# A change to a kernel

A Trainium2 kernel in raw Bass. Each change is traced through the code before it is run; then its result is given, and at the end why.

## The inputs

From the reference program:

~~~python
kernel_name = 'mk_flamingo_gated_d2_seqx_r4_3807a4'
~~~

The reference program's inputs, by name, type and shape:

~~~text
x: float32 [16, 256, 256]
ctx_1024: float32 [16, 256, 256]
g_xattn: float32 [2]
g_ffn: float32 [2]
L0_xattn_Wq: float32 [256, 256]
L0_xattn_bq: float32 [256]
L0_xattn_Wk: float32 [256, 256]
L0_xattn_bk: float32 [256]
L0_xattn_Wv: float32 [256, 256]
L0_xattn_bv: float32 [256]
L0_xattn_Wo: float32 [256, 256]
L0_xattn_bo: float32 [256]
L0_ffn_gate_w: float32 [8, 256]
L0_ffn_w1: float32 [8, 256, 896]
L0_ffn_w2: float32 [8, 896, 256]
L0_ffn_w3: float32 [8, 256, 896]
L1_xattn_Wq: float32 [256, 256]
L1_xattn_bq: float32 [256]
L1_xattn_Wk: float32 [256, 256]
L1_xattn_bk: float32 [256]
L1_xattn_Wv: float32 [256, 256]
L1_xattn_bv: float32 [256]
L1_xattn_Wo: float32 [256, 256]
L1_xattn_bo: float32 [256]
L1_ffn_router_weight: float32 [16, 256]
L1_ffn_e_bias: float32 [16]
L1_ffn_gate_w: float32 [16, 128, 256]
L1_ffn_up_w: float32 [16, 128, 256]
L1_ffn_down_w: float32 [16, 256, 128]
L1_ffn_sh_gate_w: float32 [256, 256]
L1_ffn_sh_up_w: float32 [256, 256]
L1_ffn_sh_down_w: float32 [256, 256]
~~~

## The kernel

This version passes the check below. Parts that the changes do not touch are left out, as marked.

~~~python
import math
from contextlib import ExitStack
import numpy as np
import concourse.bass as bass
from concourse import mybir
F32 = mybir.dt.float32
I32 = mybir.dt.int32
F16 = mybir.dt.float16
U32 = mybir.dt.uint32
ACT = mybir.ActivationFunctionType
ALU = mybir.AluOpType
AX = mybir.AxisListType
P = 128
D = 256
KT = D // P
B, S = 16, 256
TT = S // P
NT = B * TT
CAP = 80
RT = 8
RG = NT // RT
H, DH = 16, 16
SLOT = 32
# ... lines 24 to 28 left out
EXPERT_ROWS = 8 * B * CAP
NB = 4
ROUTE_PLACE = {10: (0, 4), 14: (1, 4), 17: (2, 5)}
ROUTE_SCATTER1 = {11: (0, 0), 12: (0, 8), 13: (0, 16), 14: (0, 24), 15: (1, 0), 16: (1, 8), 17: (1, 16), 18: (1, 24)}
# ... lines 33 to 41 stand in the diff
    sem = nc.alloc_semaphore
    waited = sem("waited")
    def hold(eng, counter, value):
        eng.wait_ge(counter, value)
# ... lines 46 to 58 left out
    gidx = sb("gather_row", [P, NT, 2], U32)
    gw = sb("gather_weight", [P, NT, 2], F32)
# ... lines 61 to 63 left out
    def weights_of(L, alloc):
        return [alloc(f"a{L}_{name}", [P, 2, KT, D], F16) for name in ("wk", "wq", "wv", "wo")] + \
            [alloc(f"a{L}_{name}", [P, D], F16) for name in ("bk", "bq", "bo")]
# ... lines 67 to 72 left out
    expert_out = nc.dram_tensor("expert_out", (EXPERT_ROWS, D), F32, kind="Internal").ap()
# ... lines 74 to 90 left out
    buffers_set = sem("a_buffers_set")
# ... lines 92 to 96 left out
    got = [sem(f"g_gathered{u}") for u in range(NB)]
    combined, seq_stats = sem("g_combined"), sem("g_stats")
# ... lines 99 to 107 left out
    SCALE_STEPS = 12
    PAIR_STEPS = 16
    E0, F0 = 8, 896
# ... lines 111 to 113 left out
    disp = nc.dram_tensor("dispatched", (E0 * ROWS0, D), F32, kind="Internal").ap()
# ... lines 115 to 118 left out
    w_load = rb("w_load", [P, 3, WP0], F32)
# ... lines 120 to 122 left out
    r_gate_w = rb("router", [P, KT, E0], F32)
    r_tri = rb("tri", [P, 2, P], F16)
    r_iota = rb("iota", [P, E0], F32)
    r_base = rb("seq_base", [P, NT], F32)
    r_lg = rb("logits", [P, RT, E0], F32)
# ... lines 128 to 159 left out
    def row_stats(dve, L, m):
        if L == 0:
            dve.wait_ge(x_loaded[m >= 2], 16 if m < 2 else 32)
        else:
            dve.wait_ge(combined, 4 * m + 4)
        if L or m:
            dve.wait_ge(seq_stats, 4 * (B * L + m))
        for t in range(TT):
            nc.vector.bn_stats(stats[:, t, :], x[:, m * TT + t, :]).then_inc(seq_stats, 1)
    def mean_and_var(dve, L, m):
        dve.wait_ge(seq_stats, 4 * (B * L + m) + 2)
        for t in range(TT):
            nc.vector.bn_aggr(mv[:, m * TT + t, :], stats[:, t, :]).then_inc(seq_stats, 1)
    def scale_step(dve, L, group, k):
        first, end = SCALE_GROUPS[group]
        if L or group or k:
            dve.wait_ge(in_scaled, SCALE_STEPS * (len(SCALE_GROUPS) * L + group) + k)
        if k == 0:
            dve.wait_ge(seq_stats, 4 * (B * L + end))
        scale_ops(nc.vector, slice(first * TT, end * TT), k).then_inc(in_scaled, 1)
# ... lines 180 to 247 left out
    def route_positions(pe, n, bank):
        by = r_msk[:, :, :].rearrange("p (b t) e -> p t b e", t=TT)
        half = RT // TT * E0
# ... lines 251 to 258 left out
    def route_choose(dve, n, bank, part):
        V = nc.vector
        if part == 0:
            logits = psum[:, bank, 0:RT * E0].rearrange("p (t e) -> p t e", e=E0)
            dve.wait_ge(lg_done, n + 1)
            link(dve, V.tensor_reduce(r_mx[:, :], logits, AX.X, ALU.max))
            V.tensor_tensor(r_lg[:, :, :], logits, r_mx[:, :].unsqueeze(2).broadcast_to([P, RT, E0]),
                            ALU.subtract).then_inc(sh_ready, 1)
        if part == 1:
            dve.wait_ge(ex_ready, n + 1)
            link(dve, V.tensor_reduce(r_rs[:, :], r_pr[:, :, :], AX.X, ALU.add))
            link(dve, V.reciprocal(r_rs[:, :], r_rs[:, :]))
            link(dve, V.tensor_tensor(r_pr[:, :, :], r_pr[:, :, :], r_rs[:, :].unsqueeze(2).broadcast_to([P, RT, E0]),
# ... lines 272 to 281 left out
        if part == 4:
            for k in range(2):
                last = V.tensor_tensor(r_oh[:, k, :, :], r_iota[:, :].unsqueeze(1).broadcast_to([P, RT, E0]),
                                       r_tf[:, :, k:k + 1].broadcast_to([P, RT, E0]), ALU.is_equal)
            link(dve, last)
            V.tensor_tensor(r_msk[:, :, :], r_oh[:, 0, :, :], r_oh[:, 1, :, :], ALU.add).then_inc(m_ready, 1)
            for k in range(2):
                V.tensor_tensor(r_tmp[:, 1, k, :, :], r_oh[:, k, :, :], r_pr[:, :, :], ALU.mult)
    def route_place(dve, n, bank, part):
        V = nc.vector
        here = slice(n * RT, (n + 1) * RT)
        if part == 0:
            dve.wait_ge(pos_done, n + 1)
            for k in range(2):
                last = V.tensor_tensor(r_tmp[:, 0, k, :, :].rearrange("p (b t) e -> p t b e", t=TT),
                                       r_oh[:, k, :, :].rearrange("p (b t) e -> p t b e", t=TT),
                                       psum[:, bank, 0:RT * E0].rearrange("p (t b e) -> p t b e", t=TT, e=E0),
# ... lines 299 to 301 left out
            link(dve, V.tensor_reduce(r_pk[:, :, :, :].rearrange("p a k t -> p (a k t)"),
                                      r_tmp[:, :, :, :, :].rearrange("p a k t e -> p (a k t) e"), AX.X, ALU.add))
        if part == 1:
            V.tensor_scalar(r_keep[:, :, :], r_pk[:, 0, :, :], float(CAP), None, ALU.is_le)
            link(dve, V.scalar_tensor_tensor(r_row[:, :, :], r_tf[:, :, :].rearrange("p t k -> p k t"), float(ROWS0),
                                             r_pk[:, 0, :, :], ALU.mult, ALU.add))
            link(dve, V.tensor_tensor(r_row[:, :, :], r_row[:, :, :],
                                      r_base[:, here].unsqueeze(1).broadcast_to([P, 2, RT]), ALU.add))
            link(dve, V.tensor_scalar(r_far[:, :, :], r_keep[:, :, :], -float(1 << 20), float(1 << 20),
                                      ALU.mult, ALU.add))
            V.tensor_tensor(r_sidx[:, :, here], r_row[:, :, :], r_far[:, :, :], ALU.add).then_inc(idx_ready, 1)
        if part == 2:
            V.tensor_tensor(gidx[:, here, :].rearrange("p t k -> p k t"), r_row[:, :, :], r_keep[:, :, :], ALU.mult)
            link(dve, V.tensor_tensor(r_pk[:, 1, :, :], r_pk[:, 1, :, :], r_keep[:, :, :], ALU.mult))
            link(dve, V.tensor_scalar(gw[:, here, :].rearrange("p t k -> p k t"), r_pk[:, 1, :, :],
                                      gate[:, 1:2], None, ALU.mult))
    def route_scatter(pool, n, j):
# ... lines 319 to 325 left out
        pool.indirect_dma_start(disp, bass.IndirectOffsetOnAxis(ap=r_sidx[:, k, n * RT + t:n * RT + t + 1], axis=0),
                                r_xhl[:, n % 3, t, :, :].rearrange("p s d -> p (s d)").bitcast(F32), None,
                                bounds_check=E0 * ROWS0 - 1, oob_is_err=False).then_inc(sent[n % 2], 16)
    def set_buffers(pool, L, v, kT2, qT2, half):
        pool.memset(v[:, :, :, :, DH:SLOT], 1.0)
        pool.memset(kT2[:, :, :, DH:SLOT], 0.0)
        last = pool.memset(qT2[:, :, :, :, DH:SLOT], 0.0)
        if L == 0:
# ... lines 334 to 340 stand in the diff
            pool.memset(kT2[:, 1, :, DH + 1:DH + 3], 1.0)
            for u in range(3):
                pool.memset(qT2[:, u, 0, :, DH + 1:DH + 2], soft)
                pool.memset(qT2[:, u, 0, :, DH + 2:DH + 3], exact - soft)
            nc.gpsimd.affine_select(half[:, :], half[:, :], [[1, P]], ALU.is_ge, 0.5, base=0, channel_multiplier=-1)
    def setup(v, kT2, qT2, half, later):
# ... lines 347 to 349 left out
        raw = [w_load[:, :, :].rearrange("p m w -> p (m w)")[:, 0:8 * KT * D].rearrange("p (i k n) -> p i k n", i=4, k=KT),
# ... lines 351 to 368 left out
        with nc.Block() as block:
            @block.sync
            def _(sp):
                sp.dma_start(graw[:, :], a["gates"]).then_inc(consts_loaded, 16)
                sp.dma_start(ident32[:, :], a["ident"]).then_inc(consts_loaded, 16)
                for L in range(2):
                    counter = weights_in[L]
                    for i, k in enumerate(("bk", "bq")):
                        sp.dma_start(bcols[L][:, i, :], a[f"L{L}_{k}"]).then_inc(counter, 16)
                    for p0 in (0, SLOT):
                        sp.dma_start(brows[L][p0:p0 + 1, :], a[f"L{L}_bo"]).then_inc(counter, 16)
                    sp.dma_start(bvcs[L][:, :], a[f"L{L}_bv"]).then_inc(counter, 16)
                    for i, k in enumerate(("wk", "wq", "wv", "wo")):
                        width = 2 * D if i < 2 else D
                        sp.dma_start(raw[L][:, i, :, 0:width], a[f"L{L}_{k}"].rearrange("p k n -> p k n")).then_inc(counter, 16)
                    if L == 0:
                        sp.dma_start(x[:, 0:2 * TT, :], x_dram[:, 0:2 * TT, :]).then_inc(x_loaded[0], 16)
                sp.dma_start(masks[:, 0:2 * P], a["L1_masks"][:, 2:4, :].rearrange("p a n -> p (a n)"))\
                  .then_inc(weights_in[1], 16)
                sp.dma_start(masks[:, 2 * P:3 * P], a["L1_masks"][:, 2, :]).then_inc(weights_in[1], 16)
                sp.dma_start(key_masks[:, 0:2 * P], a["L1_masks"][:, 0:2, :].rearrange("p a n -> p (a n)"))\
                  .then_inc(weights_in[1], 16)
                sp.dma_start(key_masks[:, 2 * P:3 * P], a["L1_masks"][:, 0, :]).then_inc(weights_in[1], 16)
                sp.dma_start(rope_in[:, 0, :], a["cos"]).then_inc(weights_in[1], 16)
                sp.dma_start(rope_in[:, 1, :], a["sin"]).then_inc(weights_in[1], 16)
                for first, end in ((2, 8), (8, 16)):
                    sp.dma_start(x[:, first * TT:end * TT, :], x_dram[:, first * TT:end * TT, :]).then_inc(x_loaded[1], 16)
                for dst, k in ((r_gate_w[:, :, :], "L0_router"), (r_tri[:, :, :], "tri"), (r_iota[:, :], "iota"),
                               (r_base[:, :], "seq_base")):
                    sp.dma_start(dst, a[k][:, 0:E0] if k == "iota" else a[k]).then_inc(r_ready, 16)
            @block.gpsimd
            def _(pool):
                for L in range(2):
                    for t in layer_weights[L][4:7]:
                        pool.memset(t[:, :], 0.0)
                    pool.memset(bvrs[L][:, :, :], 1.0)
                pool.memset(ones[:, :], 1.0).then_inc(b_set, 1)
                pool.memset(r_xT[:, :, :], 0.0).then_inc(zero_set, 1)
                pool.wait_ge(b_set, 1)
                for L in range(2):
                    pool.wait_ge(weights_in[L], WEIGHTS_IN[L])
                    for c in range(KT):
                        last = pool.tensor_scalar(bvrs[L][:, c, :], bvrs[L][:, c, :], bvcs[L][:, c:c + 1], None, ALU.mult)
                    last.then_inc(bv_rep, 1)
                    if L == 0:
                        set_buffers(pool, 0, v, kT2, qT2, half)
            @block.tensor
            def _(pe):
                for L in range(2):
                    pe.wait_ge(b_rep, L + 1)
                    pe.wait_ge(consts_loaded, 32)
                    for i in range(2):
                        for g in range(G):
                            last = nc.tensor.transpose(psum[:, 4 * L + 2 + i, g * P:(g + 1) * P], breps[L][:, i, g, :],
                                                       ident32[:, :])
                    last.then_inc(b_T, 1)
                    pe.wait_ge(bv_rep, L + 1)
                    pe.wait_ge(w_sc, L + 1)
                    for c in range(KT):
                        last = nc.tensor.matmul(psum[:, 4 * L, 0:D], bvrs[L][:, c, :], raw[L][:, 3, c, 0:D], start=c == 0,
                                                stop=c == KT - 1)
                    last.then_inc(bo_mm, 1)
                for i in range(2):
                    for t in range(TT):
                        last = nc.tensor.transpose(psum[:, 5, (i * TT + t) * P:(i * TT + t + 1) * P],
                                                   rope_in[:, i, t * P:(t + 1) * P], ident32[:, :])
                last.then_inc(r_T, 1)
            @block.scalar
            def _(act):
                A = nc.scalar.activation
                act.wait_ge(consts_loaded, 32)
                A(gate[:, :], graw[:, :], ACT.Tanh).then_inc(gate_set, 1)
                A(ident16[:, :], ident32[:, :], ACT.Copy)
                for L in range(2):
                    bk, bq, bo = layer_weights[L][4:7]
                    act.wait_ge(weights_in[L], WEIGHTS_IN[L])
                    A(breps[L][:, :, :, :], bcols[L][:, :, :].unsqueeze(3).broadcast_to([P, 2, G, P]), ACT.Copy)\
                        .then_inc(b_rep, 1)
                    for i in range(4):
                        if i == 3:
                            act.wait_ge(w_sc, L + 1)
                        dst = split(L, i)[:, 0]
                        if i < 2:
                            for c in range(KT):
                                last = A(dst[:, c], heads16(L, i)[:, c], ACT.Copy)
                            last.then_inc(w_hi, 1)
                        else:
                            A(dst, raw[L][:, i, :, 0:D], ACT.Copy).then_inc(w_hi, 1)
                    act.wait_ge(b_set, 1)
                    act.wait_ge(b_T, L + 1)
                    for i, t in enumerate((bk, bq)):
                        A(by_head(bhis[L][:, i, :]), bias_rows(L, i), ACT.Copy)
                        A(by_head(t[0:1, :]), bias_rows(L, i)[0:1], ACT.Copy)
                    act.wait_ge(bo_sum, L + 1)
                    A(bo[0:1, :], brows[L][0:1, :], ACT.Copy)
                    A(bhis[L][SLOT:SLOT + 1, 2, :], brows[L][SLOT:SLOT + 1, :], ACT.Copy).then_inc(b_hi, 1)
                act.wait_ge(r_T, 1)
                for i, t in enumerate((cos, sin)):
                    A(t[:, :, :], psum[:, 5, i * 2 * P:(i + 1) * 2 * P].rearrange("p (t n) -> p t n", t=TT)[:, :, 0:DH],
                      ACT.Copy)
            @block.vector
            def _(dve):
# ... lines 471 to 506 left out
    QT = 4
# ... lines 508 to 510 left out
    rows_ready, te_ready, r1_chain, ld1 = sem("r1_rows_ready"), sem("r1_tile_experts"), sem("r1_chain"), sem("r1_loaded")
    sent1 = [sem(f"r1_sent{b}") for b in range(RG)]
    r1 = {}
    def open_route1():
        for name, shape, dt in (("halves", [P, 2, RT, 2, D], F16), ("gather_weight", [P, NT, K1], F32),
# ... lines 516 to 530 left out
            r1[name] = r1_stack.enter_context(nc.sbuf_tensor("r1_" + name, shape, dt))
# ... lines 532 to 536 left out
    def route1_tables(dve):
        V, iota = nc.vector, r1["iota"]
        dve.wait_ge(ld1, 80)
        V.tensor_tensor(r1["up_to"][:, :, :], iota[:, :].unsqueeze(1).broadcast_to([P, E1, E1]),
                        iota[:, :].unsqueeze(2).broadcast_to([P, E1, E1]), ALU.is_le)
        V.tensor_scalar(r1["filled"][:, :], iota[:, 0:RT], float(P), None, ALU.mult)
        for t in range(QT):
            V.memset(r1["digit"][:, t:t + 1], float(E1 ** t))
        for c in range(TILES1 // E1):
            last = V.tensor_scalar(r1["tile_no"][:, c * E1:(c + 1) * E1], iota[:, :], float(c * E1), None, ALU.add)
        link1(dve, last)
    def route1_choose(dve, n, part):
# ... lines 549 to 557 left out
            link1(dve, V.tensor_tensor(sc[:, :, :], s, r1["e_bias"][:, :].unsqueeze(1).broadcast_to([P, RT, E1]), ALU.add))
# ... lines 559 to 566 left out
        if part == 1:
# ... lines 568 to 575 left out
            link1(dve, V.tensor_reduce(rank[:, :, :], gt[:, :, :, :], AX.X, ALU.add))
            link1(dve, V.tensor_scalar(rank[:, :, :], rank[:, :, :], 1.5, None, ALU.is_lt))
        if part == 2:
# ... lines 579 to 581 left out
            link1(dve, V.tensor_scalar(sc[:, :, :], sc[:, :, :], 0.0, None, ALU.add))
# ... lines 583 to 589 left out
        if part == 4:
            link1(dve, V.tensor_copy(tf[:, :, :], ti[:, :, 0:K1]))
            link1(dve, V.tensor_tensor(oh[:, :, :, :],
                                       r1["iota"][:, :].unsqueeze(1).unsqueeze(1).broadcast_to([P, RT, K1, E1]),
                                       tf[:, :, :].unsqueeze(3).broadcast_to([P, RT, K1, E1]), ALU.is_equal))
            link1(dve, V.tensor_reduce(r1["chosen"][:, :, :], oh[:, :, :, :].rearrange("p t k e -> p t e k"), AX.X, ALU.add))
            V.tensor_copy(r1["chosen16"][:, :, :], r1["chosen"][:, :, :]).then_inc(m1_ready, 1)
    def route1_place(dve, n, part):
        V = nc.vector
        here = slice(n * RT, (n + 1) * RT)
        pos, tiles, end, first, erow = r1["positions"], r1["tiles"], r1["end"], r1["first"], r1["expert_row"]
        pick, oh, tw, den, tef = r1["picked"], r1["one_hot"], r1["weight"], r1["sum"], r1["tile_f"]
        if part == 0:
# ... lines 603 to 605 left out
            link1(dve, V.tensor_reduce(tiles[:, :], r1["begun"][:, :, :], AX.X, ALU.add))
            link1(dve, V.tensor_tensor(r1["part"][:, :, :], r1["up_to"][:, :, :],
                                       tiles[:, :].unsqueeze(1).broadcast_to([P, E1, E1]), ALU.mult))
            link1(dve, V.tensor_reduce(end[:, :], r1["part"][:, :, :], AX.X, ALU.add))
            link1(dve, V.tensor_tensor(first[:, :], end[:, :], tiles[:, :], ALU.subtract))
        if part == 1:
            link1(dve, V.scalar_tensor_tensor(erow[:, :, :], first[:, :].unsqueeze(1).broadcast_to([P, RT, E1]), float(P),
                                              pos[:, 0:RT * E1].rearrange("p (t e) -> p t e", e=E1), ALU.mult, ALU.add))
            link1(dve, V.tensor_tensor(pick[:, :, :, :], oh[:, :, :, :],
                                       erow[:, :, :].unsqueeze(2).broadcast_to([P, RT, K1, E1]), ALU.mult))
            link1(dve, V.tensor_reduce(r1["row"][:, :, :], pick[:, :, :, :], AX.X, ALU.add))
            V.tensor_scalar(r1["routed_row"][:, here, :], r1["row"][:, :, :], -1.0, None, ALU.add).then_inc(rows_ready, 1)
        if part == 2:
            link1(dve, V.tensor_tensor(r1["past"][:, :, :], end[:, :].unsqueeze(1).broadcast_to([P, TILES1, E1]),
                                       r1["tile_no"][:, :].unsqueeze(2).broadcast_to([P, TILES1, E1]), ALU.is_le))
            link1(dve, V.tensor_reduce(tef[:, :], r1["past"][:, :, :], AX.X, ALU.add))
        if part == 3:
# ... lines 623 to 626 left out
            link1(dve, V.tensor_reduce(r1["packed"][:, :], by_group, AX.X, ALU.add))
# ... lines 628 to 630 left out
        if part == 4:
            link1(dve, V.tensor_reduce(tw[:, :, :], pick[:, :, :, :], AX.X, ALU.add))
            link1(dve, V.tensor_reduce(den[:, :], tw[:, :, :], AX.X, ALU.add))
            link1(dve, V.tensor_scalar(den[:, :], den[:, :], 1e-20, None, ALU.add))
# ... lines 635 to 638 left out
    def route1_logits(pe, xT, bank):
        for t in range(RT):
            for c in range(KT):
                last = nc.tensor.matmul(psum[:, bank, t * E1:(t + 1) * E1], xT[:, c, t * P:(t + 1) * P],
                                        r1["router"][:, c, :], start=c == 0, stop=c == KT - 1)
        return last
    def route1_positions(pe, n, bank):
        pe.wait_ge(m1_ready, n + 1)
        mm, tri, msk = nc.tensor.matmul, r1["tri"], r1["chosen16"]
        pos = psum[:, bank, 128:256]
        mm(pos, tri[:, 0, :], msk[:, :, :].rearrange("p t e -> p (t e)"), start=True, stop=False)
        for s in range(1, RT):
            mm(pos[:, s * E1:], tri[:, 1, :], msk[:, 0:RT - s, :].rearrange("p t e -> p (t e)"),
               start=False, stop=s == RT - 1)
        for t in range(RT):
            last = mm(psum[:, bank, 256:256 + E1], tri[:, 1, :], msk[:, t, :], start=t == 0, stop=t == RT - 1)
# ... lines 655 to 658 left out
        nc.scalar.activation(r1["positions"][:, :], psum[:, bank, 128:128 + RT * E1 + E1], ACT.Copy).then_inc(pos1_out, 1)
    def route1_scatter(pool, n, j, halves):
        t, k = j // K1, j % K1
# ... lines 662 to 667 stand in the diff
            return stack.enter_context(nc.sbuf_tensor(f"a{L}_{name}", shape, dt))
        causal_band = L == 1
        SPAN = 3 * P if causal_band else 2 * S
# ... lines 671 to 676 left out
        kT2 = sb("kT2", [P, TT, H, SLOT], F16)
        qT1 = sb("qT1", [P, TT, H, SLOT], F16)
        qT2 = sb("qT2", [P, 3, TT, H, SLOT], F16)
# ... lines 680 to 689 left out
        stt = sb("row_stats", [P, TT, 6], F32)
# ... lines 691 to 697 left out
            rows_xT[1] = sb("rows_xT32", [P, KT, RT * P], F32)
            row_halves[1] = r1["halves"]
        else:
# ... lines 701 to 747 stand in the diff
            if 0 <= m < B:
                value = (m if name in rope_only else B * L + m) * PER[name] + k + 1
                if waited_for.get((eng, name), 0) < value:
# ... lines 751 to 771 left out
        with nc.Block() as block:
            @block.sync
            def _(sp):
# ... lines 775 to 784 left out
                def slots_of_k(m):
# ... lines 786 to 788 left out
                    to_slots(m, kT2, K2, "k2")
                def half_of_q2(m, k):
# ... lines 791 to 796 left out
                    for t in range(TT):
                        sp.dma_start_transpose(Q2[:, 2 * k:2 * k + 2, t * P:(t + 1) * P],
                                               qT2[:, m % 3, t, k * 8:(k + 1) * 8, :].rearrange("p h r -> p (h r)"))\
# ... lines 800 to 806 stand in the diff
                    if 0 <= i:
                        half_of_q2(i, 1)
                    if causal_band and 0 <= i + 2 < B:
# ... lines 810 to 826 left out
            @block.tensor
            def _(pe):
# ... lines 829 to 933 left out
                def route(i, s):
# ... lines 935 to 942 left out
                    if s == 2 and i % 4 == 0 and 0 <= i // 4 - 2 < (2 if L else 3):
# ... lines 944 to 946 left out
                        if L:
                            pe.wait_ge(xT_out, B + 4 * (n + 1))
                            pe.wait_ge(ld1, 80)
# ... lines 950 to 1019 left out
            def _(act):
# ... lines 1021 to 1053 left out
                def norm(m):
                    need(act, "tx", m - 2)
                    group = [first <= m < end for first, end in SCALE_GROUPS].index(True)
                    act.wait_ge(in_scaled, SCALE_STEPS * (len(SCALE_GROUPS) * L + group + 1))
# ... lines 1058 to 1124 left out
            @block.gpsimd
            def _(pool):
# ... lines 1127 to 1133 left out
                kslots = [t.rearrange("p t h r -> p (t h) r") for t in (kT1, kT2)]
# ... lines 1135 to 1139 left out
                def lower_q(m):
                    need(pool, "qh", m)
                    need_slots(pool, "q1", m - 1)
                    first = qT1[:, :, :, :].rearrange("p t h r -> p (t h) r")
                    pool.tensor_tensor(first[:, :, DH:SLOT], qf[:, :, :].rearrange("p t (h d) -> p (t h) d", d=DH),
                                       first[:, :, 0:DH], ALU.subtract).then_inc(asem["ql"], 1)
                def sums(m, f_, r_, rot, ready):
                    need(pool, rot, m)
                    pool.tensor_tensor(f_[:, :, :], f_[:, :, :], r_[:, :, :], ALU.add).then_inc(asem[ready], 1)
# ... lines 1149 to 1152 left out
                def route(i, s):
# ... lines 1154 to 1158 left out
                    if L and i in ROUTE_SCATTER1:
                        n, j = ROUTE_SCATTER1[i]
                        if j + s == 0:
# ... lines 1162 to 1167 stand in the diff
                            mask(i, s)
                        route(i, s)
                        newton(i, s)
# ... lines 1171 to 1179 stand in the diff
                        if x3 and causal_band:
                            if s == 5:
                                sums(i + 3, qf, qr, "qrot", "qf")
# ... lines 1183 to 1186 left out
            @block.vector
            def _(dve):
                V = nc.vector
                def maximum(m, s):
# ... lines 1191 to 1198 left out
                    else:
                        last = V.tensor_reduce(qT2[:, m % 3, :, h0:h0 + 2, DH].rearrange("p t h -> p h t"),
                                               MX.rearrange("p h (t k) -> p h t k", t=TT), AX.X, ALU.max, negate=True)
                    last.then_inc(asem["max"], 1)
                    if causal_band and s % 4 == 3:
                        half = slice(s // 4 * 8, s // 4 * 8 + 8)
                        need(dve, "max", m, s)
                        V.tensor_copy(qT2[:, m % 3, 0, half, DH], bmax[:, half, 0])
                        V.tensor_tensor(qT2[:, m % 3, 1, half, DH], bmax[:, half, 1], bmax[:, half, 2], ALU.min)\
# ... lines 1208 to 1233 left out
                     .then_inc(asem["on"], 1)
                bank_of = {b_: psum[:, b_, :].rearrange("p (a d) -> p a d", d=DH) for b_ in (4, 5)}
                slots = {k: t[:, :, :, :].rearrange("p t h r -> p (t h) r")
# ... lines 1237 to 1242 stand in the diff
                        route_place(dve, *ROUTE_PLACE[i], s - 3)
                    if L and 0 <= n < 2 and 4 <= 8 * (i % 4) + s < 9:
                        route1_choose(dve, n, 8 * (i % 4) + s - 4)
                    if L and 0 <= n < 2 and 20 <= 8 * (i % 4) + s < 25:
                        route1_place(dve, n, 8 * (i % 4) + s - 20)
                for i in range(-3, B + 3):
                    for s in range(8):
                        x3, x1 = 0 <= i + 3 < B, 0 <= i + 1 < B
                        o1, o2, o3 = 0 <= i - 1 < B, 0 <= i - 2 < B, 0 <= i - 3 < B
                        if s == 3 and o2:
                            need(dve, "y", i - 2)
                            both = x[:, (i - 2) * TT:(i - 1) * TT, :]
                            V.tensor_tensor(both, psum[:, 7, :].rearrange("p (t d) -> p t d", t=TT), both, ALU.add)\
# ... lines 1256 to 1291 left out
                            V.tensor_tensor(slots["k2"][:, :, 0:DH], bank_of[5], slots["k1"][:, :, 0:DH],
                                            ALU.subtract).then_inc(asem["kl"], 1)
                        route(i, s)
# ... lines 1295 to 1314 stand in the diff
        stack.close()
    x_in = [sem(f"f_x_in{u}") for u in range(3)]
    h_done, s_done, g_done = sem("f_h_done"), sem("f_silu"), sem("f_gated")
# ... lines 1318 to 1320 left out
    def moe0():
        FT = F0 // P
        CH = 256
        NC = ROWS0 // CH
        CT = CH // P
        STEPS = E0 * NC
        eo = expert_out
# ... lines 1328 to 1330 left out
        XB, HB, YB = 3, 4, 2
        wl = w_load
        wh = fb("w_halves", [P, 2, 2, 3, WP0], F16)
        xT = fb("xT", [P, XB, 2 * KT, CH], F16)
        hsb = fb("silu", [P, 2, CH], F32)
        hp = fb("hidden", [P, 2, CH], F32)
        hT = fb("hiddenT", [P, 2, FT, CH], F16)
        y = fb("y", [P, YB, CT, D], F32)
        ZR = 6
# ... lines 1340 to 1345 stand in the diff
        eh = fb("experts1_halves", [P, 2, 2, WE1], F16)
        e_in = [sem(f"m0f_experts1_in{u}") for u in range(2)]
        e_sent = [sem(f"m0f_experts1_sent{u}") for u in range(2)]
        e_hi, e_lo = sem("m0f_experts1_hi"), sem("m0f_experts1_lo")
        w_lo = sem("m0f_w_lo")
        d_done = sem("m0f_down_done")
        y_out = sem("m0f_y_out")
        y_sent = [sem(f"m0f_y_sent{u}") for u in range(YB)]
        zeroed = sem("m0f_zeroed")
        LAST = STEPS * FT
        with nc.Block() as block:
            @block.sync
            def _(sp):
                def weights(e):
                    sp.wait_ge(w_lo, 3 * e) if e else None
                    for m in range(3):
                        sp.dma_start(wl[:, m, :], w_dram[m][e, :, :]).then_inc(w_loaded, 16)
                def load(q):
                    if q >= XB:
                        sp.wait_ge(h_done, (q - XB + 1) * FT)
                    if q < RG:
                        sp.wait_ge(sent[q % 2], 256 * (q // 2 + 1))
                    for t in range(CT):
                        r0 = q * CH + t * P
# ... lines 1370 to 1380 left out
                for q in range(STEPS):
                    if q % NC == 0 and q // NC + 1 < E0:
                        weights(q // NC + 1)
# ... lines 1384 to 1392 left out
            @block.gpsimd
            def _(pool):
                route_lower(pool, 0, 14)
                route_lower(pool, 0, 15)
                for j in range(12, 2 * RT):
                    route_scatter(pool, 1, j)
                for n in (2, 3):
                    for j in range(2 * RT):
                        route_scatter(pool, n, j)
                pool.memset(zeros[:, :, :], 0.0).then_inc(zero_set, 1)
                pool.wait_ge(zero_set, 2)
                for q in range(STEPS):
                    if q < RG * PIECES:
                        r0 = q % PIECES * P * ZR
                        pool.dma_start(routed[q // PIECES][r0:r0 + P * ZR, :].rearrange("(p t) d -> p t d", p=P),
                                       zeros[:, :, :]).then_inc(zeroed, 16)
# ... lines 1409 to 1414 stand in the diff
            @block.tensor
            def _(pe):
                mm = nc.tensor.matmul
                def hidden(v):
                    q, f_ = v // FT, v % FT
                    u = q // NC % 2
                    if f_ == 0:
                        pe.wait_ge(x_in[q % XB], 16 * CT * (q // XB + 1))
                        pe.wait_ge(w_lo, 3 * (q // NC + 1))
                    if v >= HB:
                        pe.wait_ge(g_done, v - HB + 1)
                    for m in range(2):
                        k = 0
                        for d_ in range(KT):
                            for ws_, xs_ in ((0, 0), (0, 1), (1, 0)):
                                last = mm(psum[:, v % HB, m * CH:(m + 1) * CH],
# ... lines 1431 to 1433 left out
                    last.then_inc(h_done, 1)
                def down(v):
                    q, f_ = v // FT, v % FT
                    u = q // NC % 2
# ... lines 1438 to 1442 left out
                    for t in range(CT):
                        k = 0
                        for hs_, ws_ in ((0, 0), (0, 1), (1, 0)):
                            last = mm(psum[:, 4 + 2 * (q % 2) + t, 0:D], hT[:, hs_, f_, t * P:(t + 1) * P],
                                      wh[:, u, ws_, 2, f_ * D:(f_ + 1) * D],
                                      start=f_ == 0 and k == 0, stop=f_ == FT - 1 and k == 2)
# ... lines 1449 to 1459 left out
            @block.scalar
            def _(act):
                A = nc.scalar.activation
                def weights(e, m):
                    act.wait_ge(w_loaded, (e + 1) * 48)
                    if e >= 2:
                        act.wait_ge(d_done, (e - 1) * NC * FT)
# ... lines 1467 to 1482 left out
                for v in range(LAST):
                    if v % (2 * FT) == FT + 4 and 0 < v // (2 * FT) <= E1:
                        split_next_layer(v // (2 * FT) - 1)
                    act.wait_ge(h_done, v + 1)
                    if v >= 2:
                        act.wait_ge(g_done, v - 1)
                    A(hsb[:, v % 2, :], psum[:, v % HB, 0:CH], ACT.Silu).then_inc(s_done, 1)
                    act.wait_ge(g_done, v + 1)
                    if v >= FT:
                        act.wait_ge(d_done, v - FT + 1)
                    A(hT[:, 0, v % FT, :], hp[:, v % 2, :], ACT.Copy).then_inc(hh, 1)
                    if v % (NC * FT) in (FT, 2 * FT, 3 * FT) and v // (NC * FT) + 1 < E0:
                        weights(v // (NC * FT) + 1, v % (NC * FT) // FT - 1)
            @block.vector
            def _(dve):
                V = nc.vector
                def weights(e, m):
                    dve.wait_ge(w_hi, e * 3 + m + 1)
                    V.tensor_tensor(wh[:, e % 2, 1, m, :], wl[:, m, :], wh[:, e % 2, 0, m, :],
                                    ALU.subtract).then_inc(w_lo, 1)
                def take(q):
                    dve.wait_ge(d_done, (q + 1) * FT)
                    if q >= YB:
                        dve.wait_ge(y_sent[q % YB], 16 * (q // YB))
                    bank = 4 + 2 * (q % 2)
                    V.tensor_copy(y[:, q % YB, :, :], psum[:, bank:bank + CT, 0:D]).then_inc(y_out, 1)
# ... lines 1509 to 1520 left out
                for v in range(LAST):
                    if v % (2 * FT) == FT + 5 and 0 < v // (2 * FT) <= E1:
                        split_next_layer(v // (2 * FT) - 1)
# ... lines 1524 to 1526 left out
                    V.tensor_tensor(hp[:, v % 2, :], psum[:, v % HB, CH:2 * CH], hsb[:, v % 2, :], ALU.mult)\
                     .then_inc(g_done, 1)
                    dve.wait_ge(hh, v + 1)
                    V.tensor_tensor(hT[:, 1, v % FT, :], hp[:, v % 2, :], hT[:, 0, v % FT, :], ALU.subtract)\
# ... lines 1531 to 1536 stand in the diff
        f.close()
        r0_stack.close()
    def moe1():
        NE = E1 + 2
        WE = (2 * KT + 2) * P
        CH = QT * P
# ... lines 1543 to 1549 left out
        XB, YB, GB = 3, 3, 4
# ... lines 1551 to 1556 left out
        gw, rows, te = r1["gather_weight"], r1["routed_row"], r1["tile_expert"]
        def halves(n):
            return r1["halves"][:, n] if n < 2 else later_halves[:, n - 2]
        hsb = sb("silu", [P, 2, CH], F32)
        hp = sb("hidden", [P, 2, CH], F32)
        hm = sb("hidden_halves", [P, 2, 2, CH], F16)
        hT = sb("hiddenT", [P, 2, 2, CH], F16)
        xd = sb("rowsT", [P, XB, 2 * KT, CH], F16)
        y = sb("y", [P, YB, QT, D], F32)
        with nc.sbuf_tensor("m1_xn", [P, RT, D], F32) as xn, nc.sbuf_tensor("m1_xT32", [P, KT, RT * P], F32) as xT:
            pass
        yb = sb("gathered", [P, GB, K1, D], F32)
# ... lines 1569 to 1574 left out
        y_sent = [sem(f"m1_y_sent{u}") for u in range(YB)]
# ... lines 1576 to 1578 left out
        GOT0 = 64 * (B // NB)
        SCALED = 2 * PAIR_STEPS * (B // 2)
        PIECES_AT = {3: 0}
        PER_GROUP = 4
        PACED = (("scatter", 2, 0), ("scatter", 3, 10), ("gather", 0, 18), ("gather", 1, 28), ("gather", 2, 40))
# ... lines 1584 to 1599 left out
        with nc.Block() as block:
            @block.sync
            def _(sp):
                sp.dma_start(wh[:, :, E1:NE, :], w16[:, :, E1:NE, :]).then_inc(w_in[0], 16)
                def load(l):
                    u = l % XB
                    if l >= XB:
                        sp.wait_ge(h_done, H0 + last_unit(l - XB) + 1)
# ... lines 1608 to 1620 left out
                def store(r):
                    sp.wait_ge(y_out, 2 * (L0 + r + 1))
                    r0 = r % GROUPS * CH
                    sp.dma_start(eo[r // GROUPS][r0:r0 + CH, :].rearrange("(t p) d -> p t d", p=P), y[:, r % YB, :, :])\
                      .then_inc(y_sent[r % YB], 16)
# ... lines 1626 to 1647 left out
            def _(pool):
                def scatter(b, first, end):
                    if first == 0:
                        pool.wait_ge(rows_ready, b + 1)
                        pool.wait_ge(x_lo, 2 * (b - 1))
                    for j in range(first, end):
                        route1_scatter(pool, b, j, halves(b))
                def gather(b, first, end):
                    if b == 0 and first == 0:
                        pool.wait_ge(x_lo, 4)
                        pool.wait_ge(lg_done, 2)
                    if first == 0:
                        for u in range(YB):
                            pool.wait_ge(y_sent[u], 16 * (b + 1) * GROUPS // YB)
                    for j in range(first, end):
                        t, k = j // K1, j % K1
                        nt = b * RT + t
                        if nt >= GB and k == 0:
                            pool.wait_ge(used, 2 * K1 * ((nt - GB) // 2 + 1))
                        pool.indirect_dma_start(
                            yb[:, nt % GB, k, :], None, eo[b],
                            bass.IndirectOffsetOnAxis(ap=rows[:, nt, k:k + 1], axis=0)).then_inc(got[nt % GB], 16)
                OPS = RT * K1
                for r in range(NR):
                    pool.wait_ge(h_done, H0 + U0 + r)
                    for what, b, begin in PACED:
                        first, end = (r - begin) * PER_GROUP, (r - begin + 1) * PER_GROUP
                        if 0 <= first < OPS:
                            what_of = scatter if what == "scatter" else gather
                            what_of(b, first, min(end, OPS))
                gather(3, 0, OPS)
            @block.tensor
            def _(pe):
# ... lines 1681 to 1705 left out
                def shared_hidden(j, i):
# ... lines 1707 to 1719 left out
                    last.then_inc(h_done, 1)
# ... lines 1721 to 1741 left out
                def routed_hidden(r, half, experts):
# ... lines 1743 to 1756 left out
                    if half:
                        last.then_inc(h_done, 1)
# ... lines 1759 to 1822 left out
            def _(act):
# ... lines 1824 to 1834 left out
                def take(n, k):
# ... lines 1836 to 1839 left out
                    A(xT[:, c, half * CH:(half + 1) * CH], psum[:, 4, :], ACT.Copy).then_inc(xT_out, 1)
# ... lines 1841 to 1851 left out
                def silu(q):
                    act.wait_ge(h_done, H0 + q + 1)
# ... lines 1854 to 1867 left out
                def evict(r):
                    for half in range(2):
                        act.wait_ge(y_done, 2 * (L0 + r) + half + 1)
                        if half == 0 and r >= YB:
                            act.wait_ge(y_sent[r % YB], 16 * (r // YB))
# ... lines 1873 to 1930 left out
            def _(dve):
# ... lines 1932 to 1952 left out
                def combine(pair):
                    for t in range(2):
                        nt = 2 * pair + t
                        dve.wait_ge(got[nt % GB], GOT0 + 16 * K1 * (nt // GB + 1))
                    for k in range(K1):
                        for t in range(2):
                            nt = 2 * pair + t
                            V.scalar_tensor_tensor(x[:, nt, :], yb[:, nt % GB, k, :], gw[:, nt, k:k + 1], x[:, nt, :],
                                                   ALU.mult, ALU.add).then_inc(used, 1)
                        dve.wait_ge(used, 2 * K1 * pair + 2 * (k + 1))
# ... lines 1963 to 2073 left out
    for L in range(2):
# ... lines 2075 to 2093 left out
    for L in range(2):
# ... lines 2095 to 2127 left out
~~~

## The check

Each version is built for the chip and then run in the instruction-level simulator with its race detector on. The run must end, and the outputs must be finite and agree with the reference within bounds. A version can fail by a data race, a semaphore race, a deadlock, NaN or inf, wrong values, a read of memory that it has not written, or a refusal by the build. The simulator fills memory that was never written with NaN and refuses most reads of bytes that still belong to an earlier tile.

## Change 1, to the kernel above

~~~diff
--- before.py
+++ after.py
@@ -33,9 +33,11 @@
 ROUTED_SEQS = (14, 8)
 ROUTE_SCATTER = {11: (0, 0), 12: (0, 4), 13: (0, 8), 14: (0, 12), 15: (1, 0), 16: (1, 4), 17: (1, 8)}
 SCALE_GROUPS = ((0, 2), (2, 4), (4, 8), (8, 12), (12, 16))
-GATHER_AT = {-3: (2, 3), -2: (4, 5), -1: (6, 7), 0: (8,), 1: (9,), 2: (10,), 3: (11,), 4: (12,), 5: (13,), 6: (14,), 7: (15,)}
-COMBINE_AT = {-2: (2, 3), -1: (4, 5), 0: (6, 7), 1: (8,), 2: (9,), 3: (10,), 4: (11,), 5: (12,), 6: (13,), 7: (14,), 8: (15,)}
-SCALE_AT = {-2: (1, 4, 6), 0: (2, 4, 6), 4: (3, 2, 3), 8: (4, 2, 3)}
+GATHER_AT = {-3: (4, 5), -2: (6, 7), -1: (8,), 0: (9,), 1: (10,), 2: (11,), 3: (12,), 4: (13,), 5: (14,), 6: (15,)}
+COMBINE_AT = {0: {-2: (2, 3), -1: (4, 5), 0: (6, 7), 1: (8,), 2: (9,), 3: (10,), 4: (11,), 5: (12,), 6: (13,), 7: (14,), 8: (15,)},
+              1: {-2: (4, 5), -1: (6, 7), 0: (8,), 1: (9,), 2: (10,), 3: (11,), 4: (12,), 5: (13,), 6: (14,), 7: (15,)}}
+SCALE_AT = {0: {-2: (1, 4, 6), 0: (2, 4, 6), 4: (3, 2, 3), 8: (4, 2, 3)},
+            1: {-3: (1, 0, 6), 0: (2, 2, 6), 4: (3, 2, 3), 8: (4, 2, 3)}}
 def flamingo_kernel(nc, a, out):
     def sb(name, shape, dt):
         return nc.alloc_sbuf_tensor(name, shape, dt)
@@ -334,7 +336,9 @@
             last = pool.memset(half[:, :], 1.0)
         last.then_inc(buffers_set, 1)
         pool.wait_ge(buffers_set, L + 1)
-        pool.memset(kT2[:, :, :, DH:DH + 1], 1.0)
+        last = pool.memset(kT2[:, :, :, DH:DH + 1], 1.0)
+        if L:
+            last.then_inc(buffers_set, 1)
         if L == 0:
             exact = math.sqrt(DH) * math.log(0.5)
             soft = float(np.float16(exact))
@@ -662,6 +666,21 @@
         pool.indirect_dma_start(routed[n], bass.IndirectOffsetOnAxis(ap=r1["routed_row"][:, n * RT + t, k:k + 1], axis=0),
                                 halves[:, t, :, :].rearrange("p s d -> p (s d)"), None,
                                 bounds_check=ROUTED - 1, oob_is_err=False).then_inc(sent1[n], 16)
+    def gather(pool, yb, m, t, k, rows=EXPERT_ROWS):
+        if m >= NB and t == 0 and k == 0:
+            pool.wait_ge(combined, 4 * (m - NB + 1))
+        pool.indirect_dma_start(yb[:, m % NB, t, k, :], None, expert_out[0:rows, :],
+                                bass.IndirectOffsetOnAxis(ap=gidx[:, m * TT + t, k:k + 1], axis=0))\
+            .then_inc(got[m % NB], 16)
+    def combine(dve, yb, m, k):
+        if k == 0:
+            dve.wait_ge(got[m % NB], 64 * (m // NB + 1))
+        else:
+            dve.wait_ge(combined, 4 * m + 2)
+        for t in range(TT):
+            xt = x[:, m * TT + t, :]
+            nc.vector.scalar_tensor_tensor(xt, yb[:, m % NB, t, k, :], gw[:, m * TT + t, k:k + 1], xt,
+                                           ALU.mult, ALU.add).then_inc(combined, 1)
     def attention(L):
         stack = ExitStack()
         def sb(name, shape, dt):
@@ -701,47 +720,7 @@
             half = sb("half_above", [P, P], F32)
         if causal_band:
             yb = sb("gathered", [P, NB, TT, 2, D], F32)
-        def gather(pool, m, t, k):
-            if m >= NB and t == 0 and k == 0:
-                pool.wait_ge(combined, 4 * (m - NB + 1))
-            pool.indirect_dma_start(yb[:, m % NB, t, k, :], None, expert_out,
-                                    bass.IndirectOffsetOnAxis(ap=gidx[:, m * TT + t, k:k + 1], axis=0))\
-                .then_inc(got[m % NB], 16)
-        def combine(dve, m, k):
-            if k == 0:
-                dve.wait_ge(got[m % NB], 64 * (m // NB + 1))
-            else:
-                dve.wait_ge(combined, 4 * m + 2)
-            for t in range(TT):
-                xt = x[:, m * TT + t, :]
-                nc.vector.scalar_tensor_tensor(xt, yb[:, m % NB, t, k, :], gw[:, m * TT + t, k:k + 1], xt,
-                                               ALU.mult, ALU.add).then_inc(combined, 1)
-        if causal_band:
-            with nc.Block() as block:
-                @block.sync
-                def _(sp):
-                    for k, name in (("L1_router", "router"), ("L1_e_bias", "e_bias"), ("iota", "iota"), ("less", "less"),
-                                    ("tri", "tri")):
-                        whole = r1[name][:, :] if name in ("e_bias", "iota") else r1[name][:, :, :]
-                        sp.dma_start(whole, a[k]).then_inc(ld1, 16)
-                @block.gpsimd
-                def _(pool):
-                    for m in range(2):
-                        for t in range(TT):
-                            for k in range(2):
-                                gather(pool, m, t, k)
-                    set_buffers(pool, 1, v, kT2, qT2, None)
-                @block.vector
-                def _(dve):
-                    route1_tables(dve)
-                    for m in range(2):
-                        combine(dve, m, 0)
-                        combine(dve, m, 1)
-                        row_stats(dve, 1, m)
-                        mean_and_var(dve, 1, m)
-                    for k in range(SCALE_STEPS):
-                        scale_step(dve, 1, 0, k)
-        else:
+        if not causal_band:
             setup(v, kT2, qT2, half, dict(probs=pr, o=o, ctx=xin, xn=xn, on=on, K1=K1))
         waited_for = {}
         def need(eng, name, m, k=0):
@@ -800,7 +779,13 @@
                           .then_inc(q2_in[k], 16)
                 load(0)
                 load(1)
-                if not causal_band:
+                if causal_band:
+                    for k, name in (("L1_router", "router"), ("L1_e_bias", "e_bias"), ("iota", "iota"), ("less", "less"),
+                                    ("tri", "tri")):
+                        whole = r1[name][:, :] if name in ("e_bias", "iota") else r1[name][:, :, :]
+                        sp.dma_start(whole, a[k]).then_inc(ld1, 16)
+                    sp.wait_ge(buffers_set, 3)
+                else:
                     for m, k in enumerate(("w1", "w3", "w2")):
                         sp.dma_start(w_load[:, m, :], a[f"L0_{k}"][0, :, :]).then_inc(w_loaded, 16)
                 for i in range(-3, B):
@@ -1162,6 +1147,8 @@
                             pool.wait_ge(rows_ready, n + 1)
                             pool.wait_ge(x_lo, B + 4 * (n + 1))
                         route1_scatter(pool, n, j + s, r1["halves"][:, n])
+                if causal_band:
+                    set_buffers(pool, 1, v, kT2, qT2, None)
                 for i in range(-3, B + 3):
                     for s in range(8):
                         if 0 <= i < B and not causal_band:
@@ -1171,9 +1158,9 @@
                         if causal_band and i in GATHER_AT:
                             two = len(GATHER_AT[i]) == 2
                             if two:
-                                gather(pool, GATHER_AT[i][s // 4], s // 2 % 2, s % 2)
+                                gather(pool, yb, GATHER_AT[i][s // 4], s // 2 % 2, s % 2)
                             elif s % 2:
-                                gather(pool, GATHER_AT[i][0], s // 4, s // 2 % 2)
+                                gather(pool, yb, GATHER_AT[i][0], s // 4, s // 2 % 2)
                         x3, x2 = 0 <= i + 3 < B, 0 <= i + 2 < B
                         if s == 1 and x2 and causal_band:
                             lower_k(i + 2)
@@ -1237,6 +1224,8 @@
                          for k, t in (("k1", kT1), ("k2", kT2), ("q1", qT1))}
                 def route(i, s):
                     n = i // 4 - 2
+                    if L and (i, s) == (1, 7):
+                        route1_tables(dve)
                     if not L and i % 4 == 0 and 0 <= n < 3 and 3 <= s:
                         route_choose(dve, n, 4, s - 3)
                     if not L and i in ROUTE_PLACE and 3 <= s < 6:
@@ -1295,20 +1284,20 @@
                         if i % 2 == 0 and 0 <= i // 2 - 2 < 8 and s == 3:
                             pair_first(dve, L, i // 2 - 2, 0)
                             pair_first(dve, L, i // 2 - 2, 1)
-                        if i in COMBINE_AT:
-                            apart = min(4, 8 // len(COMBINE_AT[i])) // (2 if i in SCALE_AT else 1)
-                            if s // apart < len(COMBINE_AT[i]):
-                                m, at = COMBINE_AT[i][s // apart], s % apart
+                        if i in COMBINE_AT[L]:
+                            apart = min(4, 8 // len(COMBINE_AT[L][i])) // (2 if i in SCALE_AT[L] else 1)
+                            if s // apart < len(COMBINE_AT[L][i]):
+                                m, at = COMBINE_AT[L][i][s // apart], s % apart
                                 if at == 0 and causal_band:
-                                    combine(dve, m, 0)
+                                    combine(dve, yb, m, 0)
                                 if at == apart // 4 and causal_band:
-                                    combine(dve, m, 1)
+                                    combine(dve, yb, m, 1)
                                 if at == apart // 2:
                                     row_stats(dve, L, m)
                                 if at == apart // 2 + apart // 4:
                                     mean_and_var(dve, L, m)
-                        if i in SCALE_AT:
-                            group, s0, per_slot = SCALE_AT[i]
+                        if i in SCALE_AT[L]:
+                            group, s0, per_slot = SCALE_AT[L][i]
                             if s >= s0:
                                 for k in range((s - s0) * per_slot, min((s - s0 + 1) * per_slot, SCALE_STEPS)):
                                     scale_step(dve, L, group, k)
@@ -1340,6 +1329,12 @@
         PIECES = ROUTED // (P * ZR)
         zeros = fb("zeros", [P, ZR, 2 * D], F16)
         w_dram = [a["L0_w1"], a["L0_w3"], a["L0_w2"]]
+        early = w_load[:, :, :].rearrange("p m w -> p (m w)")[:, 0:NB * TT * 2 * D]\
+            .rearrange("p (n t k d) -> p n t k d", n=NB, t=TT, k=2)
+        LATE = (E0 - 1) * NC
+        GATHERS_BEHIND = {LATE: (0, 6), LATE + 1: (6, 16)}
+        COMBINE_IN = {(LATE + 2) * FT + 3 + 4 * m: m for m in range(4)}
+        SCALE_IN = (E0 * NC - 1) * FT + 3
         w_hi = sem("m0f_w_hi")
         E1, WE1 = 18, 768
         el = fb("experts1_load", [P, 2, WE1], F32)
@@ -1409,6 +1404,17 @@
                     pool.wait_ge(y_out, q + 1)
                     pool.dma_start(eo[q * CH:(q + 1) * CH, :].rearrange("(t p) d -> p t d", p=P), y[:, q % YB, :, :])\
                         .then_inc(y_sent[q % YB], 16)
+                    if q in GATHERS_BEHIND:
+                        first, end = GATHERS_BEHIND[q]
+                        for j in range(first, end):
+                            if j == 0:
+                                pool.wait_ge(w_lo, 3 * E0)
+                            if j in (0, 12):
+                                for u in range(YB):
+                                    done = LATE + j // 12
+                                    pool.wait_ge(y_sent[u], 16 * len(range(u, done + 1, YB)))
+                            pool.wait_ge(h_done, (q + 1) * FT + 5 + 2 * (j - first) // 3)
+                            gather(pool, early, j // 4, j // 2 % 2, j % 2, (LATE + 1 + j // 12) * CH)
                 for u in range(YB):
                     pool.wait_ge(y_sent[u], 16 * (STEPS // YB))
                 pool.wait_ge(zeroed, 16 * RG * PIECES)
@@ -1531,6 +1537,16 @@
                      .then_inc(hl, 1)
                     if v % FT == 3 and v >= FT:
                         take(v // FT - 1)
+                    for first, m in COMBINE_IN.items():
+                        if first <= v < first + 2:
+                            combine(dve, early, m, v - first)
+                        if v == first + 2:
+                            row_stats(dve, 1, m)
+                        if v == first + 3:
+                            mean_and_var(dve, 1, m)
+                    if SCALE_IN <= v:
+                        for k in range(3):
+                            scale_step(dve, 1, 0, 3 * (v - SCALE_IN) + k)
                     if v % (NC * FT) in (FT, 2 * FT, 3 * FT) and v // (NC * FT) + 1 < E0:
                         weights(v // (NC * FT) + 1, v % (NC * FT) // FT - 1)
                 take(STEPS - 1)
~~~

### Trace

1. Hunks in order.
- Tables: GATHER_AT now starts at m=4; COMBINE_AT and SCALE_AT are keyed by layer.
- `set_buffers`: for L=1 the kT2 column memset adds a second increment to `buffers_set`.
- `gather` and `combine` move to kernel scope and take `yb`; `gather` gains `rows`, slicing `expert_out`.
- The layer-1 preamble block is removed: table DMAs, gathers m=0,1, `set_buffers`, `route1_tables`, combines, stats, scale group 0.
- Layer-1 sync queue: the five `ld1` DMAs and a wait `buffers_set` ≥ 3.
- Layer-1 pool: `set_buffers` before its loop, and new call arguments.
- Vector `route`: `route1_tables` at (1,7); combine and scale use the per-layer tables.
- `moe0`: `early` is a view of `w_load`; 16 gathers behind steps 35 and 36; combines, stats and scale on the vector queue.

2. Constants. EXPERT_ROWS = 8·16·80 = 10240 and `disp` has E0·ROWS0 rows, so ROWS0 = 1280. FT = 7, NC = 5, STEPS = 40, LAST = 280, LATE = 35. COMBINE_IN starts at v = 262, 266, 270, 274; SCALE_IN = 276, so v = 276..279 gives k = 0..11, exactly SCALE_STEPS.

3. Does `early` fit, and are its bytes free? It takes 4·2·2·256 = 4096 fp32 per partition. Setup already slices 8·KT·D = 4096 elements from the same flattened tensor, so it fits. The last `wl` users are the expert-7 splits at v = 217, 224, 231. The vector split waits `w_hi` before reading and raises `w_lo`; pool waits `w_lo` ≥ 24 at j=0, so both the scalar and vector reads are finished. The sync queue reloads only for `q // NC + 1 < E0`, so no later load exists. The WAR suspicion is answered by `pool.wait_ge(w_lo, 3 * E0)`.

4. Do the gathers read landed rows? At q=35 the waits are 16·18 on both `y_sent` slots, covering stores 0..35, or rows below 9216. At j=12 (q=36) they are 16·19 and 16·18, covering rows below 9472. Each slot has exactly that many DMAs issued by then, so a wait cannot be met by a later store. The Trainium skill's page on DMA says only the full count means all data landed; these are full counts. The ranges read are `expert_out[0:9216]` for j<12 and `[0:9472]` after. Store 36 writes 9216..9471 while j=6..11 read below 9216; stores 37+ write from 9472. No overlap.

5. Could an index exceed the slice? `r_row` is expert·1280 + position + `seq_base`, kept positions being at most 80. The `seq_base` contents are not printed; 80 rows per sequence per expert follows from EXPERT_ROWS. Expert 7: sequence 2 ends by 8960+240 = 9200, sequence 3 by 9280. Dropped tokens give row·0 = 0. All are inside. `gidx` and `gw` for tiles 0..7 come from group n=0, placed at i=10 of the layer-0 attention, before this block.

6. Does the new pacing deadlock? Vector at v=255 runs take(35); pool stores 35, then waits `h_done` 257 up to 260. Combine m=0 at v=262 needs j=0..3, at most `h_done` 259. Vector has consumed hidden 262 by then, so `h_done` ≥ 263. For m=1 at v=266, j=6,7 sit behind `y_out` ≥ 37, raised by take(36) at v=262, which precedes the combine in that trip; their `h_done` need is 264. For m=2 at 270, j=11 needs 267. For m=3 at 274, j=15 needs 270, and store 36 needs only landing. Meanwhile take(37) at v=269 needs store 35, take(38) at 276 needs store 36 (issued before the second gather batch), and take(39) needs store 37. No cycle.

7. Vector chain. The first row_stats(1,0) waits `combined` 4 and `seq_stats` 64, layer 0's total. Row_stats(1,3) at v=276 waits 76, reached at v=273. Scale k=0 waits `in_scaled` 60 and `seq_stats` 72 (m=0,1 done). Combine k=1 waits 4m+2, then bn_stats waits 4m+4, so RAW on `x` is counted. Nothing printed in `moe0` reads x tiles 0..7 otherwise. The combine's operands are SBUF fp32 starting at partition 0, legal for this engine.

8. Layer-1 hand-over. Pool gather m=4 at i=-3 waits `combined` 4, m=7 waits 16, both from `moe0`. m=8 at i=-1 waits 20, raised at vector i=-2 from gathers of i=-3. m=15 at i=6 waits 48, raised at i=3. `got` for m=4 is 128, the second set of 64, issued only after m=0 was consumed. Totals stay 256, matching GOT0. The layer-1 `yb` is a separate buffer from `early`, but the counters and m % NB continue.

9. Scale in layer 1. Group 1 at i=-3 waits `in_scaled` 72 (group 0 ended there) and `seq_stats` 80 (m=2,3 done in `moe0`). Group 2 at i=0 s=2 needs 96; m=7 finishes at i=-1. Group 3 at i=4 needs m=11, done at i=3; group 4 at i=8 needs m=15, done at i=7. With i=0 `apart` is 2: s=0 both combines, s=1 stats and means. Layer 0 keeps its old tables.

10. Removed barrier: is `set_buffers` still ahead of its readers? Layer 0 leaves `buffers_set` at 1, the qT2 memset makes 2, which the pool waits for, and the kT2 column makes 3. Sync waits 3 before its loop, so slot transposes of kT2 and qT2 follow. Vector writes qT2 column DH only after the maxima matmuls, which need K/Q slots loaded by transposes behind that same sync wait; the same wait orders v's ones before the context matmuls. Writers of 0:DH touch other bytes. `load(0)` and `load(1)` precede the wait; their bodies are left out, and pool's memsets wait on nothing from them.

11. Tables. `ld1` gets 5·16 = 80, and `route1_tables` waits 80 at (1,7), before `route1_choose` at i=8. `link1` stays on the vector queue in code order. PE also waits `ld1` 80. `r1` was already open for the removed preamble, so the new positions have their tensors.

12. Forecast. The riskiest access is the gather into `early` from a partly written `expert_out`; it is closed by the `w_lo` wait, the `y_sent` counts and the row slice. No failure was found; residual risk lies in unprinted `load`, `seq_base` and `scale_ops`. A pass is expected.

Verdict before the run: it passes the check (chance of passing: 86 in 100).

### Result

The version passed the check. It also gave the right result on a Trainium2 chip.

## Why change 1 passed

A near version deadlocked:

~~~text
DeadlockException: Deadlock detected!
simulate(): machine quiescent with 31 timeline(s) still parked — deadlock:
  core 0 I-321: parked on SemWait { wait: SyncWait { sync_type: semaphore, id: 127, ant_name: Some("a_ql"), wait_mode: sem_ge_imm, wait_value: Some(2), wait_reg: None }, receive_overhead_ns: 0 }
  core 0 I-4766: parked on SemWait { wait: SyncWait { sync_type: semaphore, id: 178, ant_name: Some("scale_chain_of_attention"), wait_mode: sem_ge_imm, wait_value: Some(24), wait_reg: None }, receive_overhead_ns: 8 }
[cut]
~~~

From that version to this one:

~~~diff
--- before.py
+++ after.py
@@ -667,8 +667,8 @@
                                 halves[:, t, :, :].rearrange("p s d -> p (s d)"), None,
                                 bounds_check=ROUTED - 1, oob_is_err=False).then_inc(sent1[n], 16)
-    def gather(pool, yb, m, t, k):
+    def gather(pool, yb, m, t, k, rows=EXPERT_ROWS):
         if m >= NB and t == 0 and k == 0:
             pool.wait_ge(combined, 4 * (m - NB + 1))
-        pool.indirect_dma_start(yb[:, m % NB, t, k, :], None, expert_out,
+        pool.indirect_dma_start(yb[:, m % NB, t, k, :], None, expert_out[0:rows, :],
                                 bass.IndirectOffsetOnAxis(ap=gidx[:, m * TT + t, k:k + 1], axis=0))\
             .then_inc(got[m % NB], 16)
@@ -1286,5 +1286,5 @@
                             pair_first(dve, L, i // 2 - 2, 1)
                         if i in COMBINE_AT[L]:
-                            apart = min(4, 8 // len(COMBINE_AT[L][i])) // (2 if i == 0 else 1)
+                            apart = min(4, 8 // len(COMBINE_AT[L][i])) // (2 if i in SCALE_AT[L] else 1)
                             if s // apart < len(COMBINE_AT[L][i]):
                                 m, at = COMBINE_AT[L][i][s // apart], s % apart
@@ -1415,5 +1415,5 @@
                                     pool.wait_ge(y_sent[u], 16 * len(range(u, done + 1, YB)))
                             pool.wait_ge(h_done, (q + 1) * FT + 5 + 2 * (j - first) // 3)
-                            gather(pool, early, j // 4, j // 2 % 2, j % 2)
+                            gather(pool, early, j // 4, j // 2 % 2, j % 2, (LATE + 1 + j // 12) * CH)
                 for u in range(YB):
                     pool.wait_ge(y_sent[u], 16 * (STEPS // YB))
~~~

The near version broke in layer 0. In both layers the vector queue runs both the statistics and the scaling.

At i = -2, `COMBINE_AT[0]` gives (2, 3) and `SCALE_AT[0]` gives (1, 4, 6). Group 1's first `scale_step`, at s = 4, waits `seq_stats` ≥ 4·4 = 16, so sequences 2 and 3 must be finished. With `// (2 if i in SCALE_AT[L] else 1)`, `apart` is 2. Sequence 2's statistics come at s = 1 and sequence 3's at s = 3, both ahead of s = 4.

The near version halved only for `i == 0`, so `apart` was 4. Sequence 3's `row_stats` came at s = 6 and its `mean_and_var` at s = 7, behind the wait at s = 4 in the same queue. At that wait the count could reach only 12.

Group 1 therefore never scales. The parked wait for 24 on `scale_chain_of_attention` fits `norm`: `SCALE_STEPS * (0 + 1 + 1)` = 24. It is likely that the `a_ql` wait follows from the same stall. The vector wait itself lies in the cut part of the message.

The rule comes from the code: a wait cannot be met by an increment that stands later in its own in-order queue. The kernel before the change had the same halving, as `i in SCALE_AT`.

The trace in hindsight. The forecast was right. The recounted values hold: v = 262 to 279, row limits 9216 and 9472, `seq_stats` 64, 72, 76, 80 and 96, `in_scaled` 60 and 72, `combined` 4 to 48.

Step 9 came nearest to the deciding line but ran `apart` by hand only for layer 1 at i = 0, and passed layer 0 with "keeps its old tables". The tables are indeed the same, but the near version broke in layer 0 with those tables, through the divisor.

Steps 5, 10 and 12 rested on left-out `seq_base`, `load` and `scale_ops`. The pass settles those doubts for the check, and the chip gave the right result.

To carry over. When a schedule table is split by layer, run the slot arithmetic that reads it for every layer and every entry, and check that each wait in an in-order queue stands behind the increments of that queue that it counts.
